# A change to a kernel

A Trainium2 kernel in raw Bass. Each change is traced through the code before it is run; then its result is given, and at the end why.

## The inputs

From the reference program:

~~~python
kernel_name = 'mk_adj_resnorm_d1_adj_r2_1de125'
_drawn_inputs = setup_inputs
def setup_inputs(seed: int=0):
    np.random.seed(seed)
    _w = jnp.asarray
    def _rec_inputs():
        import jax
        import jax.numpy as jnp
        _gk = jax.random.key(seed)
        x = -0.0005207 + 1.001 * jax.random.normal(jax.random.fold_in(_gk, 1), (2048, 256), jnp.float32)
        _a = jax.random.bernoulli(jax.random.fold_in(_gk, 2), 0.0078125, (2048, 2048))
        adj = _a.astype(jnp.int32)
        return (x, adj)
    x, adj = _rec_inputs()
    def _L0_gnn_setup():
        import jax, jax.numpy as jnp
        import numpy as np
        N = 2048
        STATE_DIM = 256
        OUTPUT_DIM = 256
        N_STEPS = 5
        W_STD = 0.02
        def _lin_params(key, out_dim, in_dim):
            W = jax.random.normal(key, (out_dim, in_dim), dtype=jnp.float32) * W_STD
            b = jnp.zeros((out_dim,), dtype=jnp.float32)
            return (W, b)
        key = jax.random.key(seed)
        ks = jax.random.split(key, 10)
        prop_state = jax.random.normal(ks[0], (N, STATE_DIM), dtype=jnp.float32)
        A = jax.random.randint(ks[1], (N, N), 0, 2, dtype=jnp.int64)
        in_W, in_b = _lin_params(ks[2], STATE_DIM, STATE_DIM)
        out_W, out_b = _lin_params(ks[3], STATE_DIM, STATE_DIM)
        r_W, r_b = _lin_params(ks[4], STATE_DIM, 3 * STATE_DIM)
        z_W, z_b = _lin_params(ks[5], STATE_DIM, 3 * STATE_DIM)
        h_W, h_b = _lin_params(ks[6], STATE_DIM, 3 * STATE_DIM)
        o1_W, o1_b = _lin_params(ks[7], STATE_DIM, STATE_DIM)
        o2_W, o2_b = _lin_params(ks[8], OUTPUT_DIM, STATE_DIM)
        return {'prop_state': prop_state, 'A': A, 'in_W': in_W, 'in_b': in_b, 'out_W': out_W, 'out_b': out_b, 'r_W': r_W, 'r_b': r_b, 'z_W': z_W, 'z_b': z_b, 'h_W': h_W, 'h_b': h_b, 'o1_W': o1_W, 'o1_b': o1_b, 'o2_W': o2_W, 'o2_b': o2_b}
    _L0_gnn_all = _L0_gnn_setup()
    _L0_gnn_in = {k: v for k, v in _L0_gnn_all.items() if k in ('in_W', 'in_b', 'out_W', 'out_b', 'r_W', 'r_b', 'z_W', 'z_b', 'h_W', 'h_b', 'o1_W', 'o1_b', 'o2_W', 'o2_b')}
    del _L0_gnn_all
    return {'x': x, 'adj': adj, 'L0_gnn_in_W': _L0_gnn_in['in_W'], 'L0_gnn_in_b': _L0_gnn_in['in_b'], 'L0_gnn_out_W': _L0_gnn_in['out_W'], 'L0_gnn_out_b': _L0_gnn_in['out_b'], 'L0_gnn_r_W': _L0_gnn_in['r_W'], 'L0_gnn_r_b': _L0_gnn_in['r_b'], 'L0_gnn_z_W': _L0_gnn_in['z_W'], 'L0_gnn_z_b': _L0_gnn_in['z_b'], 'L0_gnn_h_W': _L0_gnn_in['h_W'], 'L0_gnn_h_b': _L0_gnn_in['h_b'], 'L0_gnn_o1_W': _L0_gnn_in['o1_W'], 'L0_gnn_o1_b': _L0_gnn_in['o1_b'], 'L0_gnn_o2_W': _L0_gnn_in['o2_W'], 'L0_gnn_o2_b': _L0_gnn_in['o2_b']}
def setup_inputs(seed=0):
    import zlib
    import numpy as np
    out = dict(_drawn_inputs(seed))
    spreads = {'L0_gnn_in_b': (0.0, 0.1),
     'L0_gnn_out_b': (0.0, 0.1),
     'L0_gnn_r_b': (0.0, 0.8),
     'L0_gnn_z_b': (0.0, 0.8),
     'L0_gnn_h_b': (0.0, 0.797),
     'L0_gnn_o1_b': (0.0, 0.1),
     'L0_gnn_o2_b': (0.0, 0.1)}
    factors = {'L0_gnn_r_W': 8.0}
    for name, (base, spread) in spreads.items():
        noise = np.random.default_rng([zlib.crc32(name.encode()), seed]).standard_normal(out[name].shape)
        drawn = base * np.exp(spread * noise) if base else spread * noise
        out[name] = jnp.asarray(drawn.astype(out[name].dtype))
    for name, factor in factors.items():
        out[name] = (out[name] * factor).astype(out[name].dtype)
    return out
~~~

## The kernel

This version passes the check below. Parts that the changes do not touch are left out, as marked.

~~~python
import concourse.bass as bass
from concourse import mybir
from contextlib import ExitStack
F32 = mybir.dt.float32
F16 = mybir.dt.float16
F8 = mybir.dt.float8e4
I32 = mybir.dt.int32
U32 = mybir.dt.uint32
ACT = mybir.ActivationFunctionType
ALU = mybir.AluOpType
AX = mybir.AxisListType.X
RMAX = bass.bass_isa.ReduceOp.max
RADD = bass.bass_isa.ReduceOp.add
P = 128
N = 2048
D = 256
STEPS = 5
FT = D // P
JT = N // P
CW = 512
CH = N // CW
JC = CW // P
# ... lines 23 to 28 left out
LAST = STEPS - 1
# ... lines 30 to 33 left out
LN_EPS = 1e-5
NEWTON = 3
# ... lines 36 to 53 left out
def gnn_program(nc, x, x_t, adj, adj_t, io_w, gate_w, o_w, bias, o2_b, out):
    ctx = ExitStack()
    with ctx:
        def sb(name, shape, dt):
            return ctx.enter_context(nc.sbuf_tensor(name, shape, dt))
        def sem(name):
            return ctx.enter_context(nc.semaphore(name))
        def need(eng, s, value):
            if value > 0:
                eng.wait_ge(s, value)
# ... lines 64 to 115 left out
        ow = deg_words[:, 2 * FT * D:].rearrange("p (k m) -> p k m", k=FT)
        diag_words = sb("diag_words", [P, JT * P // 2], F32)
        b2_all = diag_words[:, 0:D]
        xsum_a = diag_words[:, :]
        tmp = sb("tmp", [P, STG * N], F32)
        stage = tmp[:, :].bitcast(I32).rearrange("p (s n) -> p s n", s=STG)
# ... lines 122 to 145 left out
        ln_st = sb("ln_st", [P, 2 * JC, 6], F32)
        ln_mv = sb("ln_mv", [P, 2 * JC, 2], F32)
        ln_t = sb("ln_t", [P, 6, 2 * JC], F32)
        PX, SIG, PW, OMG, OMGP, UG, UO1, UO2, OM1, OM2, T0, T1, SIGX = [scal[:, i:i + 1] for i in range(13)]
        bank = [ctx.enter_context(nc.psum_tensor(f"bank{i}", [P, CW], F32)) for i in range(8)]
        bank_a, bank_b, bank_c, bank_e, bank_f = bank[0], bank[1], bank[2], bank[3], bank[7]
        gate_bank = bank[4:7]
        pair_banks = ((bank[4], bank[5], bank[6], bank_b), (bank_c, bank_a, bank_e, bank_f),
                      (bank[4], bank[5], bank[6], bank_b))
# ... lines 155 to 195 left out
        s_turn = [[sem(f"s_turn{i}{b}") for b in range(2)] for i in range(3)]
        s_xs, s_xc, s_x22, s_xh, s_xl = sem("s_xs"), sem("s_xc"), sem("s_x22"), sem("s_xh"), sem("s_xl")
        s_o1, s_hid, s_hh, s_hl = sem("s_o1"), sem("s_hid"), sem("s_hh"), sem("s_hl")
        s_o2, s_y, s_ln, s_norm = sem("s_o2"), sem("s_y"), sem("s_ln"), sem("s_norm")
# ... lines 200 to 206 stand in the diff
        def cols(c):
            return slice(c * CW, (c + 1) * CW)
        def feat(f):
            return slice(f * P, (f + 1) * P)
        def part_of(h):
            return slice(h * HW, (h + 1) * HW)
        def last_cols(h):
            return slice((CH - 1) * CW + h * HW, (CH - 1) * CW + (h + 1) * HW)
        def pq_rows(t, c, k):
            return pq[:, c, k, :, :] if t == 0 else pq_late[:, c - 2, k, :, :]
        def paired(t, g):
            return g < 2 or t < LAST
# ... lines 219 to 239 left out
        def rs_before(n):
# ... lines 241 to 244 left out
            return FT * CH + len(RS_ORDER) * pairs + (FT * (c - 2) if t == LAST and c > 2 else 0)
        def state_done(n, f):
            t, c = n // CH, n % CH
            if t == 0 or t == LAST and c >= 2:
# ... lines 249 to 255 left out
        def operand_block(xo, part, mm):
            if xo in (X11, X12):
                return 4 * part + 2 * mm + (1 if xo == X12 else 0)
            if xo == X22:
                return 8 + 10 * part + mm
            return 10 + 10 * part + 2 * (xo - XS1) + mm
        turn_blocks = (slice(0, 8), slice(8, 18), slice(18, 28))
# ... lines 263 to 270 left out
        def wait_turned(eng, f, n):
            for part in ((1, 2) if f else (0,)):
                for b in range(2):
                    need(eng, s_turn[part][b], 16 * turns(n, b))
        def p0_bank(c, f):
            return (2 * FT + 2 * c + f) % 8
# ... lines 277 to 286 stand in the diff
        def final_split_at(c):
            return CH + (0, 1, 4)[c]
        def turned(t, c):
            return {1: (c - 1, 0), 2: (c - 1, 1)} if t == 0 and c > 0 else {}
        def turn_parts(t):
            ns = range(CH * t, CH * (t + 1))
            return [(n, f) for n in ns for f in range(FT)]
        def part_done(n, f):
# ... lines 295 to 304 stand in the diff
        @block.sync
        def _(sp):
            io_v = io_w.rearrange("(k p) m -> p k m", p=P)
            gw_v = gate_w.rearrange("(k p) m -> p k m", p=P)
# ... lines 309 to 313 left out
            sp.dma_start(bias_sb[:, :], bias).then_inc(s_bias, 16)
# ... lines 315 to 326 left out
            for k in range(2 * JT):
# ... lines 328 to 333 left out
                if k in (11, 15, 19, 23):
                    f, part = (k - 11) // 8, (k - 11) // 4 % 2
                    ns = slice(part * N // 2, (part + 1) * N // 2)
# ... lines 337 to 361 left out
            def turn_rows(t):
# ... lines 363 to 367 left out
                for n in range(CH * t, CH * (t + 1)):
                    sp.wait_ge(s_xl, part_done(n, 0))
                    need(sp, s_p4, 4 * t)
# ... lines 371 to 397 left out
            def load_rest(c):
                if c >= 2:
                    sp.wait_ge(s_out[c % 2], 32)
                sp.dma_start(y[:, c % 2, :, :], x_v[:, c * JC:(c + 1) * JC, :]).then_inc(s_xr[c % 2], 16)
            for t in range(1, STEPS):
                if t == LAST:
                    sp.wait_ge(s_xl, 2 * CH * LAST)
                    sp.dma_start(b2_all, o2_b.partition_broadcast(P)).then_inc(s_b2, 16)
                for at in range(4 * (t - 1) + 1, 4 * t + 1):
                    if at == 4 * LAST - 1:
                        sp.wait_ge(s_gate, GT * (CH * LAST + 2))
                        load_rest(0)
                        load_rest(1)
                    if at < 4 * LAST:
                        load_group(at)
                if t < LAST:
# ... lines 414 to 423 left out
        def _(pool):
# ... lines 425 to 451 left out
            pool.wait_ge(s_b2, 16)
            for c in range(CH):
                pool.wait_ge(s_xr[c % 2], 16 * (c // 2 + 1))
# ... lines 455 to 475 stand in the diff
                for k in range(FT):
                    act.wait_ge(s_fold, 3 * d + k + 1)
                    nc.scalar.copy(fold[:, FT * d + k, 0:CW], bank[FT * d + k][:, :])
                act.wait_ge(s_fold, 3 * d + 3)
                nc.scalar.copy(fold[:, FT * d:FT * d + FT, CW:GD],
                               bank[4 + d][:, :].rearrange("p (k m) -> p k m", k=FT)).then_inc(s_fev, 1)
# ... lines 482 to 503 left out
            for c in range(CH):
                for f in range(FT):
                    act.wait_ge(s_q0, 2 * c + f + 1)
                    nc.scalar.activation(pq[:, c, FT + f, 0, :], bank[2 * c + f][:, :], ACT.Copy, scale=PSC * XDOWN) \
                        .then_inc(s_q0h, 1)
            def split_hi(c, at, new, scale=SIGX):
# ... lines 510 to 512 left out
                need(act, s_new, FT * new)
                if at < CH:
                    need(act, s_gate, GT * (at - 2) + 4)
                if at == split_at(LAST, 2):
                    act.wait_ge(s_o1, FT)
                if at == split_at(LAST, 3):
                    act.wait_ge(s_o1, 2 * FT)
                nc.scalar.activation(split[:, c % 2, 0, :, :], state_t[:, :, cols(c)], ACT.Identity, scale=scale) \
                    .then_inc(s_sph, 1)
            def state_hi(t, p):
                act.wait_ge(s_new, FT * (CH * (t - 1) + 2 * p + 2))
                act.wait_ge(s_gate, GT * pair_at(t, p))
                nc.scalar.activation(sop[:, Y11:Y22, 0, :], state_t[:, :, cols(2 * p)], ACT.Identity, scale=SIGX)
                nc.scalar.activation(sop[:, Y22, 0, :], state_t[:, 1, cols(2 * p + 1)], ACT.Identity, scale=SIGX) \
                    .then_inc(s_soph, 1)
                act.wait_ge(s_ts, 4 * pair_index(t, p) + 4)
                nc.scalar.activation(sop[:, YT1:, 0, :], state_sums_at, ACT.Identity, scale=SIGX).then_inc(s_soph, 1)
# ... lines 530 to 532 left out
            def rows_hi(n, f):
# ... lines 534 to 537 left out
                if f == 0:
                    act.wait_ge(s_new, state_done(at, 0))
                    for part in range(3):
                        need(act, s_turn[part][turn_slot(n)], 16 * turns(n - 1, turn_slot(n)))
# ... lines 542 to 544 left out
                    nc.scalar.activation(turn[:, 0:4 * P], new[:, 0, :], ACT.Identity, scale=SIGX).then_inc(s_xh, 1)
# ... lines 546 to 548 left out
            def rows_hi_x22(n):
                c = turn_chunk(n)
                act.wait_ge(s_new, state_done(n - n % CH + c, 1))
                nc.scalar.activation(turn_slots[turn_slot(n)][:, 8 * P:10 * P].rearrange("p (m n) -> p m n", m=2),
                                     state_t[:, 1, cols(c)].rearrange("p (m e n) -> p e m n", m=2, e=2)[:, 1],
                                     ACT.Identity, scale=SIGX).then_inc(s_x22, 1)
            def rows_hi_sums(n):
                act.wait_ge(s_xs, n + 1)
                act.wait_ge(s_x22, n + 1)
                nc.scalar.activation(turn_slots[turn_slot(n)][:, 10 * P:18 * P], row_sum_words(n), ACT.Identity,
                                     scale=SIGX).then_inc(s_xh, 1)
            def gate_act(n, gi):
                dst = (r_buf, z_buf, h_buf)[gi // FT]
                act.wait_ge(s_gate, GT * n + gi + 1)
                if gi < 2 * FT:
                    need(act, s_new, FT * n if n > CH and n % CH == 2 else FT * n + gi % FT - 1)
                nc.scalar.activation(dst[:, gi % FT, :], gate_bank[gi % 3][:, :],
                                     ACT.Tanh if gi >= 2 * FT else ACT.Sigmoid,
                                     bias=bias_sb[:, 4 + gi:5 + gi], scale=UG).then_inc(s_act, 1)
            def reset_hi(n, f):
                act.wait_ge(s_rs, FT * n + f + 1)
                nc.scalar.activation(rs16[:, 0, f, :], r_buf[:, f, :], ACT.Identity, scale=SIGX).then_inc(s_rsh, 1)
            def seed(n, c, gi):
                need(act, s_act, GT * n if n == CH * LAST + 2 and gi < 3 else GT * n + gi - 2)
                if n == CH * LAST + 2 and gi == 0:
                    act.wait_ge(s_hid, FT + 1)
                if n == CH * LAST + 2 and gi in (1, 2):
                    act.wait_ge(s_y, JC + (4 if gi == 1 else 2))
                nc.scalar.activation(gate_bank[gi % 3][:, :], deg[:, 0, cols(c)], ACT.Identity,
                                     scale=vdeg[:, 0, gi:gi + 1]).then_inc(s_c0, 1)
            def gates(t, c):
                n = CH * t + c
                moves = turned(t, c)
                for gi in range(2 * FT if n == CH * STEPS - 1 else GT):
# ... lines 583 to 585 left out
                    elif c < CH - 1:
# ... lines 587 to 593 left out
                    if t < LAST and c == CH - 1 and gi == 4:
# ... lines 595 to 601 left out
                    if t == LAST and c == CH - 1 and gi == 0:
                        split_hi(2, final_split_at(2), n, SIG)
                    if t == LAST and c == CH - 1 and gi == 2:
                        head_act(2)
            def last_act(i):
# ... lines 607 to 609 left out
                nc.scalar.activation(h_buf[:, f, part_of(h)], gate_bank[gi % 3][:, part_of(h)], ACT.Tanh,
                                     bias=bias_sb[:, 4 + gi:5 + gi], scale=UG).then_inc(s_qact, 1)
            def last_split_hi(i):
                h, f = QUARTERS[i]
                act.wait_ge(s_qnew, i + 1)
                nc.scalar.activation(split[:, 1, 0, f, part_of(h)], state_t[:, f, last_cols(h)], ACT.Identity,
                                     scale=SIG).then_inc(s_finh, 1)
            def last_hidden(i):
                h, m = QUARTERS[i]
                act.wait_ge(s_o1, FT * (CH - 1) + i + 1)
                nc.scalar.activation(hid[:, m, part_of(h)], last_hidden_bank(h, m)[:, part_of(h)], ACT.Tanh,
                                     bias=bias_sb[:, 10 + m:11 + m], scale=UO1).then_inc(s_hid, 1)
                act.wait_ge(s_hid, FT * (CH - 1) + i + 1)
# ... lines 623 to 631 stand in the diff
                    nc.scalar.activation(hid[:, m, :], hidden_bank(c, m)[:, :], ACT.Tanh,
                                         bias=bias_sb[:, 10 + m:11 + m], scale=UO1).then_inc(s_hid, 1)
            def copy_p1(t, g):
                act.wait_ge(s_p1, 4 * (t - 1) + g + 1)
                need(act, s_yl, y_before(t, g))
# ... lines 637 to 641 left out
            def y_hi(t, g, name):
# ... lines 643 to 645 left out
                elif name == "y22":
                    act.wait_ge(s_y22, at + 1)
                elif name == "y12":
                    act.wait_ge(s_y12, at + 1)
                elif name == "y21":
                    act.wait_ge(s_y21, at + 1)
                elif name == "t1":
                    act.wait_ge(s_d1, at + 1)
                elif name == "t2":
                    act.wait_ge(s_d2, at + 1)
                elif name == "t3":
# ... lines 657 to 666 left out
                nc.scalar.activation(y_dst(t, g, name)[:, 0, :], src, ACT.Copy, scale=PSC).then_inc(s_yh, 1)
# ... lines 668 to 693 left out
            def pair_seed(t, p, gate, s):
# ... lines 695 to 701 left out
                elif gate == 1:
# ... lines 703 to 705 left out
                row, scale = pair_term(p, gate, s, 0)
                nc.scalar.activation(pair_banks[gate][s][:, :], row, ACT.Identity, scale=scale).then_inc(s_c0, 1)
            def pair_copy(t, p, gate):
# ... lines 709 to 712 left out
                need(act, s_g22, unit)
# ... lines 714 to 717 left out
            def pair_act(t, p, gate, i):
# ... lines 719 to 726 left out
                nc.scalar.activation(h_pair[s] if gate == 2 else slot, slot, ACT.Tanh if gate == 2 else ACT.Sigmoid,
                                     bias=bias_sb[:, 4 + gi:5 + gi], scale=UG).then_inc(s_act, 1)
            def pair_reset_hi(t, p, name):
# ... lines 730 to 743 left out
                nc.scalar.activation(dst, src, ACT.Identity, scale=SIGX).then_inc(s_rsh, 1)
# ... lines 745 to 779 left out
            def p0_hi(c, f):
                act.wait_ge(s_p0, 2 * c + f + 1)
                nc.scalar.activation(pq[:, c, f, 0, :], bank[p0_bank(c, f)][:, :], ACT.Copy, scale=PSC * XDOWN) \
                    .then_inc(s_p0h, 1)
            for k in range(JT + 1, 2 * JT):
                cast_rows(k)
                if JT + 3 <= k < JT + 3 + CH:
                    c = k - JT - 3
                    act.wait_ge(s_dg, c + 1)
                    nc.scalar.copy(deg[:, 0, cols(c)], bank[p0_bank(1, 1)][:, :]).then_inc(s_deg_in, 1)
# ... lines 790 to 795 left out
            def degrees_even(c):
                act.wait_ge(s_dg, CH + c + 1)
                nc.scalar.copy(deg[:, 1, cols(c)], bank[4 + c][:, :]).then_inc(s_deg_even, 1)
# ... lines 799 to 813 left out
            for t in range(1, STEPS):
# ... lines 815 to 822 left out
                if t < LAST:
# ... lines 824 to 845 left out
            last_act(3)
            last_hidden(0)
            last_split_hi(3)
# ... lines 849 to 862 stand in the diff
            def link(ins):
                chain[0] += 1
                ins.then_inc(s_sc, 1)
# ... lines 866 to 874 left out
            link(nc.vector.tensor_scalar(PX.bitcast(U32), T0.bitcast(U32), EXP_BITS, None, ALU.bitwise_and))
# ... lines 876 to 886 left out
            for d in range(2):
# ... lines 888 to 892 left out
                nc.vector.scalar_tensor_tensor(v_part[:, d, :], gw[:, FT * d + 1, :],
                                               bias_sb[:, FT * d + 1:FT * d + 2], v_part[:, d, :],
                                               ALU.mult, ALU.add).then_inc(s_vpart, 1)
# ... lines 896 to 903 left out
            link(nc.vector.tensor_scalar(PW.bitcast(U32), T1.bitcast(U32), EXP_BITS, None, ALU.bitwise_and))
# ... lines 905 to 908 left out
            def split_raw(done, dst, src, scale):
                nc.vector.tensor_scalar(dst[0], src, scale, None, ALU.mult).then_inc(s_wh, 1)
                dve.wait_ge(s_wh, done)
                nc.vector.scalar_tensor_tensor(dst[1], src, scale, dst[0], ALU.mult, ALU.subtract).then_inc(s_wl, 1)
# ... lines 913 to 957 left out
            for d in range(2):
                for m in range(GT):
                    part = v_part[:, d, feat(m)]
# ... lines 961 to 1005 left out
            for c in (1, 3):
                dve.wait_ge(s_dg, CH + c + 1)
                nc.vector.tensor_copy(deg[:, 1, cols(c)], bank[4 + c][:, :]).then_inc(s_deg_odd, 1)
# ... lines 1009 to 1022 left out
            def row_sums(n):
# ... lines 1024 to 1037 left out
                nc.vector.tensor_tensor(s1, b21, b22, ALU.add).then_inc(s_xc, 1)
# ... lines 1039 to 1043 left out
            def degree_part(n, c, gi):
                slot = gate_bank[gi % 3][:, :]
                dve.wait_ge(s_c0, GT * n + gi + 1)
                nc.vector.scalar_tensor_tensor(slot, deg[:, 1, cols(c)], vdeg[:, 1, gi:gi + 1], slot,
                                               ALU.mult, ALU.add).then_inc(s_c1, 1)
# ... lines 1049 to 1070 left out
            def gates(t, c):
# ... lines 1072 to 1091 left out
                if t == LAST and c == CH - 1:
# ... lines 1093 to 1115 left out
                if t == LAST and c == CH - 1:
                    head_split(2)
                keep_part(n, c, 1)
                if t == LAST and c == CH - 1:
# ... lines 1120 to 1129 left out
                if c == CH - 1 and t < LAST:
                    rows_lo(n, 0)
                update(n, c, 1)
                if c == CH - 1 and t < LAST:
# ... lines 1134 to 1138 left out
            def last_update(i):
                h, f = QUARTERS[i]
                z, r = z_buf[:, f, part_of(h)], r_buf[:, f, part_of(h)]
                dve.wait_ge(s_qact, i + 1)
                nc.vector.tensor_tensor(z, z, h_buf[:, f, part_of(h)], ALU.mult).then_inc(s_qzh, 1)
                dve.wait_ge(s_qzh, i + 1)
                dve.wait_ge(s_keep, FT * (CH * STEPS - 1) + f + 1)
                nc.vector.tensor_tensor(state_t[:, f, last_cols(h)], z, r, ALU.subtract).then_inc(s_qnew, 1)
            def last_split_lo(i):
                h, f = QUARTERS[i]
                dve.wait_ge(s_finh, i + 1)
                nc.vector.scalar_tensor_tensor(split[:, 1, 1, f, part_of(h)], state_t[:, f, last_cols(h)], SIG,
                                               split[:, 1, 0, f, part_of(h)], ALU.mult, ALU.subtract) \
                    .then_inc(s_finl, 1)
            def last_hidden_lo(i):
                h, m = QUARTERS[i]
# ... lines 1155 to 1187 stand in the diff
                    dve.wait_ge(s_hid, k)
                    nc.vector.tensor_scalar(hid16[:, m, 0, :], hid[:, m, :], TOP, None, ALU.mult).then_inc(s_hh, 1)
                    dve.wait_ge(s_hh, k)
                    nc.vector.scalar_tensor_tensor(hid16[:, m, 1, :], hid[:, m, :], TOP, hid16[:, m, 0, :],
                                                   ALU.mult, ALU.subtract).then_inc(s_hl, 1)
            ln_chain = [0]
            def ln_link(ins):
                ln_chain[0] += 1
                ins.then_inc(s_ln, 1)
                dve.wait_ge(s_ln, ln_chain[0])
            def statistics(c, j):
                dve.wait_ge(s_y, JC * c + j + 1)
                return nc.vector.bn_stats(ln_st[:, (JC if c == CH - 1 else 0) + j, :], y[:, c % 2, j, :])
            def residual_rows(c, js):
                dve.wait_ge(s_xb, c + 1)
                for i, j in enumerate(js):
# ... lines 1204 to 1206 left out
                    nc.vector.scalar_tensor_tensor(rows, head_rows(c, j), UO2, rows, ALU.mult, ALU.add) \
                        .then_inc(s_y, 1)
                    if i > 0:
                        statistics(c, js[i - 1])
                ln_link(statistics(c, js[-1]))
            def residual(c):
                residual_rows(c, range(JC))
            def add_rows(c, js):
                dve.wait_ge(s_xb, c + 1)
                for j in js:
                    dve.wait_ge(s_o2, 2 * c + 1 + (j if c == CH - 1 else j // 2))
                    rows = y[:, c % 2, j, :]
                    nc.vector.scalar_tensor_tensor(rows, head_rows(c, j), UO2, rows, ALU.mult, ALU.add) \
                        .then_inc(s_y, 1)
            def aggregate(js):
                for j in js:
                    last = nc.vector.bn_aggr(ln_mv[:, j, :], ln_st[:, j, :])
                ln_link(last)
            def inverse_root(n):
                var, a, b, r = [ln_t[:, i, 0:n] for i in range(4)]
                ln_link(nc.vector.tensor_scalar(var, ln_mv[:, 0:n, 1], LN_EPS, None, ALU.add))
                ln_link(nc.vector.tensor_scalar(a.bitcast(U32), var.bitcast(U32), 1, None, ALU.logical_shift_right))
                ln_link(nc.vector.tensor_scalar(r.bitcast(I32), a.bitcast(I32), -1.0, float(0x5F3759DF),
                                                ALU.mult, ALU.add))
                for _ in range(NEWTON):
# ... lines 1232 to 1250 stand in the diff
                                            ln_t[:, 3, at + j:at + j + 1], ALU.subtract, ALU.mult).then_inc(s_norm, 1)
            def layer_norm(c):
                aggregate(range(JC))
                inverse_root(JC)
                normalize(c, 0, range(JC))
            def sums_u(t, g):
# ... lines 1257 to 1259 left out
                need(dve, s_yl, y_before(t, g))
# ... lines 1261 to 1264 left out
                nc.vector.tensor_tensor(sum_u, bank_b[:, :], sum_1, ALU.add).then_inc(s_sumu, 1)
            def sums_v(t, g):
# ... lines 1267 to 1269 left out
                nc.vector.tensor_tensor(sum_v, bank_e[:, :], sum_u, ALU.add).then_inc(s_u4, 1)
            def y_sum(t, g, name):
                at = 4 * (t - 1) + g
                if name == "y22":
                    dve.wait_ge(s_p7, at + 1)
                    dve.wait_ge(s_u4, at + 1)
                    nc.vector.tensor_tensor(sum_1, bank_f[:, :], sum_v, ALU.add).then_inc(s_y22, 1)
                elif name == "y12":
                    dve.wait_ge(s_p3, at + 1)
                    dve.wait_ge(s_y22, at + 1)
                    nc.vector.tensor_tensor(sum_v, bank_c[:, :], sum_v, ALU.add).then_inc(s_y12, 1)
                elif name == "y21":
                    dve.wait_ge(s_p4, at + 1)
                    dve.wait_ge(s_u4, at + 1)
                    nc.vector.tensor_tensor(sum_u, bank_f[:, :], sum_u, ALU.add).then_inc(s_y21, 1)
                elif name == "t3":
# ... lines 1286 to 1289 left out
                elif name == "t1":
# ... lines 1291 to 1294 left out
                    elif t > 1:
                        dve.wait_ge(s_xl, 2 * CH * t)
                    nc.vector.tensor_tensor(y_sum_at(g, "t1"), sum_v, bank_a[:, :], ALU.subtract).then_inc(s_d1, 1)
                elif name == "t2":
# ... lines 1299 to 1337 left out
            def state_weights():
# ... lines 1339 to 1345 left out
                nc.vector.tensor_tensor(s1, a21, a22, ALU.add).then_inc(s_ssum, 1)
# ... lines 1347 to 1362 left out
            def weight_sums(d):
# ... lines 1364 to 1367 left out
                nc.vector.tensor_tensor(s1, a21, a22, ALU.add).then_inc(s_wsum, 1)
# ... lines 1369 to 1445 left out
            def pair_degree(t, p, gate, s):
                slot = pair_banks[gate][s][:, :]
                row, scale = pair_term(p, gate, s, 1)
                dve.wait_ge(s_c0, GT * pair_at(t, p) + 4 * gate + s + 1)
                nc.vector.scalar_tensor_tensor(slot, row, scale, slot, ALU.mult, ALU.add).then_inc(s_c1, 1)
            def pair_sum_u(t, p, gate):
# ... lines 1452 to 1456 left out
                nc.vector.tensor_tensor(sum_b, slots[1][:, :], sum_a, ALU.add).then_inc(s_gu, 1)
            def pair_sum_12(t, p, gate):
# ... lines 1459 to 1461 left out
                nc.vector.tensor_tensor(slots[1][:, :], slots[2][:, :], sum_b, ALU.add).then_inc(s_g12, 1)
            def pair_sum_22(t, p, gate):
                unit, slots = pair_unit(t, p, gate), pair_banks[gate]
                dve.wait_ge(s_gp7, unit + 1)
                nc.vector.tensor_tensor(sum_a, slots[3][:, :], sum_b, ALU.add).then_inc(s_gv, 1)
                dve.wait_ge(s_gv, unit + 1)
                nc.vector.tensor_tensor(slots[2][:, :], slots[2][:, :], sum_a, ALU.add).then_inc(s_g22, 1)
# ... lines 1469 to 1575 left out
            for t in range(1, STEPS):
# ... lines 1577 to 1587 left out
                if t < LAST:
# ... lines 1589 to 1607 left out
                    gates(t, 3)
            add_rows(CH - 1, range(JC // 2))
            add_rows(CH - 1, range(JC // 2, JC))
            for j in range(JC):
# ... lines 1612 to 1620 stand in the diff
                wide = [(bank[FT * d + k][:, :], k, 0, CW) for k in range(FT)]
                narrow = [(bank[4 + d][:, k * D:(k + 1) * D], k, CW, GD) for k in range(FT)]
                order = [(p, ct) for ct in range(FT) for p in wide] + [(p, ct) for p in narrow for ct in range(FT)]
                for (dst, k, lo, hi), ct in order:
# ... lines 1625 to 1629 left out
            def adj_mm(dst, adj8, j, part, f, c):
                return nc.tensor.matmul(dst[:, :], state_n[:, j, part, feat(f)], adj8[:, j, cols(c)],
                                        start=j == 0 and part == 0, stop=j == JT - 1 and part == 1)
            pe.wait_ge(s_fev, 1)
            for j in range(JQ):
# ... lines 1635 to 1639 left out
                for b in (0, 1, 2, 3, 4, 5, 6, 7):
# ... lines 1641 to 1644 left out
                    for part in range(2):
                        adj_mm(bank[b], a8, j, part, b % 2, b // 2)
            pe.wait_ge(s_snl, JT)
            pe.wait_ge(s_cast, JT)
            for c in range(CH):
                for f in range(FT):
                    for j in range(JQ, JT):
                        for part in range(2):
                            last = adj_mm(bank[2 * c + f], a8, j, part, f, c)
                    last.then_inc(s_q0, 1)
            def spread_degrees(d, c, dst):
                nc.tensor.matmul(dst[:, :], ones[:, :], diag[d][:, c * JC:(c + 1) * JC, :],
                                 start=True, stop=True).then_inc(s_dg, 1)
            late_c, late_f = 1, 1
            late_bank = bank[p0_bank(late_c, late_f)]
            pe.wait_ge(s_const, 2)
            for j in range(JQ):
                pe.wait_ge(s_cast, JT + j + 1)
                for c in (2, 3, 0, 1):
                    for f in range(FT):
# ... lines 1665 to 1669 left out
                        for part in range(2):
                            adj_mm(bank[p0_bank(c, f)], at8, j, part, f, c)
# ... lines 1672 to 1677 left out
                if j == DEG_ROWS - 1:
                    pe.wait_ge(s_deg_in, CH)
                    for i in range(DEG_ROWS):
                        for part in range(2):
                            adj_mm(late_bank, at8, i, part, late_f, late_c)
            pe.wait_ge(s_cast, 2 * JT)
            for c in range(CH):
                for f in range(FT):
                    for j in range(JQ, JT):
                        for part in range(2):
                            last = adj_mm(bank[p0_bank(c, f)], at8, j, part, f, c)
                    last.then_inc(s_p0, 1)
                    if c == 2 and f == 1:
                        pe.wait_ge(s_diag, 2)
                        for i in range(CH):
                            pe.wait_ge(s_p0h, i + 1)
                            pe.wait_ge(s_p0l, i + 1)
                            spread_degrees(1, i, bank[4 + i])
            def product(dst, at, xo, mo, pairs, first=True, final=True):
                pe.wait_ge(s_place[mo], 16 * (at + 1))
                for m in pairs:
                    for part in range(2):
                        last = nc.tensor.matmul(dst[:, :], xop[:, m // 2, operand_block(xo, part, m % 2), :],
                                                place8[:, mo, m, :],
                                                start=first and m == pairs[0] and part == 0,
                                                stop=final and m == pairs[-1] and part == 1,
# ... lines 1704 to 1841 left out
            def pair_gate(t, p, gate):
# ... lines 1843 to 1863 left out
                for s in PAIR_ORDER[gate]:
# ... lines 1865 to 1867 left out
                    elif s == 1:
                        pe.wait_ge(s_g12, unit + 1)
                        pair_product(t, p, gate, slots[1], "y22", block_sum(4), final=True).then_inc(s_gate, 2)
                    elif s == 3:
                        pe.wait_ge(s_g21, unit + 1)
                        pair_product(t, p, gate, slots[3], "t4", block(1, 1), final=True).then_inc(s_gate, 1)
            def head_hidden(c):
                if c == 1:
                    pe.wait_ge(s_y, JC)
# ... lines 1877 to 1887 left out
            def head_out(c):
                if 0 < c:
                    pe.wait_ge(s_y, JC * c)
                for j in range(JC):
                    for k in range(FT):
                        if j == 0:
                            pe.wait_ge(s_hl, FT * c + k + 1)
                        for wp, xp in PASSES:
                            last = nc.tensor.matmul(head_rows(c, j), hid16[:, k, xp, j * P:(j + 1) * P],
                                                    o16[:, k, wp, D:2 * D],
                                                    start=k == 0 and (wp, xp) == PASSES[0] and j % 2 == 0,
                                                    stop=k == FT - 1 and (wp, xp) == PASSES[-1],
                                                    skip_group_check=True)
                    if j % 2:
                        last.then_inc(s_o2, 1)
            def last_gate(i):
# ... lines 1904 to 1909 left out
                for k in (2, 3, 0, 1, 4, 5):
                    if k >= 2 * FT:
                        pe.wait_ge(s_rsl, rs_before(n) + k - 2 * FT + 1)
                    for wp, xp in PASSES:
                        rhs = pq_rows(LAST, CH - 1, k)[:, xp, part_of(h)] if k < 2 * FT else \
# ... lines 1915 to 1918 left out
            def last_hidden(h):
                for k in range(FT):
                    pe.wait_ge(s_finl, FT * h + k + 1)
                    for m in range(FT):
# ... lines 1923 to 1925 left out
                                                    start=k == 0 and (wp, xp) == PASSES[0],
                                                    stop=k == FT - 1 and (wp, xp) == PASSES[-1],
                                                    skip_group_check=True)
                        if k == FT - 1:
                            last.then_inc(s_o1, 1)
            def last_out(h):
                if h == 1:
                    pe.wait_ge(s_qact, len(QUARTERS))
                for k in range(FT):
                    pe.wait_ge(s_hl, FT * (CH - 1 + h) + k + 1)
                    for j in range(h * JC // 2, (h + 1) * JC // 2):
                        for wp, xp in PASSES:
                            last = nc.tensor.matmul(head_rows(CH - 1, j), hid16[:, k, xp, j * P:(j + 1) * P],
                                                    o16[:, k, wp, D:2 * D],
# ... lines 1940 to 1944 left out
            def gates(t, c):
                for gi in range(GT):
                    if t == LAST and c == CH - 1 and gi >= 2 * FT:
                        break
# ... lines 1949 to 1956 stand in the diff
            for t in range(1, STEPS):
                first_group(t)
                group(t, 1)
# ... lines 1960 to 1963 left out
                if t < LAST:
                    for gate in range(3):
                        pair_gate(t, 1, gate)
                else:
                    gates(t, 2)
# ... lines 1969 to 1974 stand in the diff
                last_out(h)
def kernel(x, adj, L0_gnn_in_W, L0_gnn_in_b, L0_gnn_out_W, L0_gnn_out_b, L0_gnn_r_W, L0_gnn_r_b, L0_gnn_z_W,
           L0_gnn_z_b, L0_gnn_h_W, L0_gnn_h_b, L0_gnn_o1_W, L0_gnn_o1_b, L0_gnn_o2_W, L0_gnn_o2_b):
# ... lines 1978 to 1983 left out
    arrays = {
# ... lines 1985 to 1991 left out
        "bias": np.concatenate([np.asarray(b).reshape(FT, P).T for b in biases], axis=1),
# ... lines 1993 to 1998 left out
    out = nc.dram_tensor("out", (N, D), F32, kind="ExternalOutput").ap()
# ... lines 2000 to 2002 left out
~~~

## The check

Each version is built for the chip and then run in the instruction-level simulator with its race detector on. The run must end, and the outputs must be finite and agree with the reference within bounds. A version can fail by a data race, a semaphore race, a deadlock, NaN or inf, wrong values, a read of memory that it has not written, or a refusal by the build. The simulator fills memory that was never written with NaN and refuses most reads of bytes that still belong to an earlier tile.

## Change 1, to the kernel above

~~~diff
--- before.py
+++ after.py
@@ -200,7 +200,7 @@
         s_var, s_root, s_rstd, s_norm_a = sem("s_var"), sem("s_root"), sem("s_rstd"), sem("s_norm_a")
         s_finh, s_finl = sem("s_finh"), sem("s_finl")
         s_qgate, s_qact, s_qzh, s_qnew = sem("s_qgate"), sem("s_qact"), sem("s_qzh"), sem("s_qnew")
-        s_qhh, s_pool = sem("s_qhh"), sem("s_pool")
+        s_qhh = sem("s_qhh")
         s_xr = [sem("s_xr0"), sem("s_xr1")]
         s_xb = sem("s_xb")
         s_out = [sem("s_out0"), sem("s_out1")]
@@ -277,10 +277,10 @@
         def hidden_bank(c, m):
             return bank[m] if c == 2 else bank[4 + m]
         def last_hidden_bank(h, m):
-            return bank[((4, 7), (2, 3))[h][m]]
+            return bank[((4, 7), (0, 1))[h][m]]
         def head_rows(c, j):
             if c == CH - 1:
-                return bank[(0, 1, 5, 6)[j]][:, 0:D]
+                return bank[(4, 7, 5, 6)[j]][:, 0:D]
             return bank[2 + j // 2 if c == 2 else 6 - j // 2][:, (j % 2) * D:(j % 2 + 1) * D]
         def split_at(t, c):
             return c if t == 0 else CH + c
@@ -295,10 +295,14 @@
             return 2 * CH * (n // CH) + turn_parts(n // CH).index((n, f)) + 1
         def store_rows(sp, c):
             for h in range(2):
-                if c < 2 or (c == CH - 1 and h == 0):
-                    sp.wait_ge(s_norm, JC * min(c, 2) + 2 * h + 2)
+                if c < 2:
+                    sp.wait_ge(s_norm, JC * c + 2 * h + 2)
+                elif c == CH - 1:
+                    sp.wait_ge(s_norm, 2 * JC + 1 + 2 * h + 2)
                 else:
-                    sp.wait_ge(s_norm_a, 2 * h + 2 if c == 2 else JC + 2)
+                    sp.wait_ge(s_norm_a, 2 + h)
+                    if h == 1:
+                        sp.wait_ge(s_norm, 2 * JC + 1)
                 sp.dma_start(out.rearrange("(j p) f -> p j f", p=P)[:, c * JC + 2 * h:c * JC + 2 * h + 2, :],
                              y[:, c % 2, 2 * h:2 * h + 2, :]).then_inc(s_out[c % 2], 16)
         block = ctx.enter_context(nc.Block())
@@ -455,21 +459,6 @@
                 for j in range(JC):
                     last = nc.gpsimd.tensor_tensor(y[:, c % 2, j, :], y[:, c % 2, j, :], b2_all, ALU.add)
                 last.then_inc(s_xb, 1)
-            var, a, b, r, mr = [ln_t[:, i, 0:JC] for i in range(5)]
-            pool.wait_ge(s_var, 1)
-            for i in range(NEWTON):
-                need(pool, s_pool, 4 * i)
-                nc.gpsimd.tensor_tensor(a, r, r, ALU.mult).then_inc(s_pool, 1)
-                pool.wait_ge(s_pool, 4 * i + 1)
-                nc.gpsimd.tensor_tensor(b, a, var, ALU.mult).then_inc(s_pool, 1)
-                pool.wait_ge(s_pool, 4 * i + 2)
-                nc.gpsimd.tensor_scalar(a, b, -0.5, 1.5, ALU.mult, ALU.add).then_inc(s_pool, 1)
-                pool.wait_ge(s_pool, 4 * i + 3)
-                nc.gpsimd.tensor_tensor(r, a, r, ALU.mult).then_inc(s_pool, 1)
-            pool.wait_ge(s_pool, 4 * NEWTON)
-            nc.gpsimd.tensor_tensor(b, ln_mv[:, 0:JC, 0], r, ALU.mult).then_inc(s_pool, 1)
-            pool.wait_ge(s_pool, 4 * NEWTON + 1)
-            nc.gpsimd.tensor_scalar(mr, b, -1.0, None, ALU.mult).then_inc(s_rstd, 1)
         @block.scalar
         def _(act):
             def fold_out(d):
@@ -623,9 +612,8 @@
                 nc.scalar.activation(hid16[:, m, 0, part_of(h)], hid[:, m, part_of(h)], ACT.Copy, scale=TOP) \
                     .then_inc(s_qhh, 1)
             def normalize_act(c, j):
-                at = j if c == CH - 2 else JC + j
-                nc.scalar.activation(y[:, c % 2, j, :], y[:, c % 2, j, :], ACT.Identity, scale=ln_t[:, 3, at:at + 1],
-                                     bias=ln_t[:, 4, at:at + 1]).then_inc(s_norm_a, 1)
+                nc.scalar.activation(y[:, c % 2, j, :], y[:, c % 2, j, :], ACT.Identity, scale=ln_t[:, 3, j:j + 1],
+                                     bias=ln_t[:, 4, j:j + 1]).then_inc(s_norm_a, 1)
             def head_act(c):
                 for m in range(FT):
                     act.wait_ge(s_o1, FT * c + m + 1)
@@ -849,14 +837,11 @@
             last_hidden(1)
             last_hidden(2)
             last_hidden(3)
+            act.wait_ge(s_var, 1)
+            nc.scalar.activation(ln_t[:, 5, :], ln_t[:, 0, :], ACT.Sqrt).then_inc(s_root, 1)
             act.wait_ge(s_rstd, 1)
-            for j in range(JC):
+            for j in range(JC - 1):
                 normalize_act(CH - 2, j)
-            act.wait_ge(s_var, 2)
-            nc.scalar.activation(ln_t[:, 5, JC:], ln_t[:, 0, JC:], ACT.Sqrt).then_inc(s_root, 1)
-            act.wait_ge(s_rstd, 2)
-            for j in range(JC // 2, JC):
-                normalize_act(CH - 1, j)
         @block.vector
         def _(dve):
             chain = [0]
@@ -1155,33 +1140,24 @@
                 dve.wait_ge(s_qhh, i + 1)
                 nc.vector.scalar_tensor_tensor(hid16[:, m, 1, part_of(h)], hid[:, m, part_of(h)], TOP,
                                                hid16[:, m, 0, part_of(h)], ALU.mult, ALU.subtract).then_inc(s_hl, 1)
-            def first_root():
-                var, a, r = [ln_t[:, i, 0:JC] for i in (0, 1, 3)]
-                ln_link(nc.vector.tensor_scalar(var, ln_mv[:, 0:JC, 1], LN_EPS, None, ALU.add))
-                ln_link(nc.vector.tensor_scalar(a.bitcast(U32), var.bitcast(U32), 1, None, ALU.logical_shift_right))
-                nc.vector.tensor_scalar(r.bitcast(I32), a.bitcast(I32), -1.0, float(0x5F3759DF), ALU.mult, ALU.add) \
-                    .then_inc(s_var, 1)
             def last_updates():
+                for i in range(3):
+                    last_update(i)
+                    last_split_lo(i)
+                last_update(3)
                 add_rows(2, range(JC // 2))
+                last_split_lo(3)
+                add_rows(2, range(JC // 2, JC))
                 statistics(2, 0)
                 statistics(2, 1)
-                add_rows(2, range(JC // 2, JC))
+                last_hidden_lo(0)
                 statistics(2, 2)
                 stats = statistics(2, 3)
-                last_update(0)
+                last_hidden_lo(1)
                 ln_link(stats)
                 aggregate(range(JC))
-                last_split_lo(0)
-                first_root()
-                last_update(1)
-                last_split_lo(1)
-                last_update(2)
-                last_split_lo(2)
-                last_update(3)
-                last_hidden_lo(0)
-                last_split_lo(3)
-                for i in range(1, 4):
-                    last_hidden_lo(i)
+                last_hidden_lo(2)
+                last_hidden_lo(3)
             def head_split(c):
                 for m in range(FT):
                     k = FT * c + m + 1
@@ -1232,19 +1208,17 @@
                     ln_link(nc.vector.tensor_tensor(a, r, r, ALU.mult))
                     ln_link(nc.vector.scalar_tensor_tensor(b, a, -0.5, var, ALU.mult, ALU.mult))
                     ln_link(nc.vector.scalar_tensor_tensor(r, b, 1.5, r, ALU.add, ALU.mult))
-            def variance(part):
-                js = slice(part * JC, (part + 1) * JC)
-                nc.vector.tensor_scalar(ln_t[:, 0, js], ln_mv[:, js, 1], LN_EPS, None, ALU.add).then_inc(s_var, 1)
-            def inverse_root_by_act(part):
-                js = slice(part * JC, (part + 1) * JC)
-                var, a, b, r, mr, root = [ln_t[:, i, js] for i in range(6)]
-                dve.wait_ge(s_var, part + 1)
-                dve.wait_ge(s_root, part)
+            def variance():
+                nc.vector.tensor_scalar(ln_t[:, 0, :], ln_mv[:, :, 1], LN_EPS, None, ALU.add).then_inc(s_var, 1)
+            def inverse_root_by_act():
+                var, a, b, r, mr, root = [ln_t[:, i, :] for i in range(6)]
+                dve.wait_ge(s_var, 1)
+                dve.wait_ge(s_root, 1)
                 ln_link(nc.vector.reciprocal(r, root))
                 ln_link(nc.vector.tensor_tensor(a, r, r, ALU.mult))
                 ln_link(nc.vector.scalar_tensor_tensor(b, a, -0.5, var, ALU.mult, ALU.mult))
                 ln_link(nc.vector.scalar_tensor_tensor(r, b, 1.5, r, ALU.add, ALU.mult))
-                nc.vector.scalar_tensor_tensor(mr, ln_mv[:, js, 0], -1.0, r, ALU.mult, ALU.mult).then_inc(s_rstd, 1)
+                nc.vector.scalar_tensor_tensor(mr, ln_mv[:, :, 0], -1.0, r, ALU.mult, ALU.mult).then_inc(s_rstd, 1)
             def normalize(c, at, js):
                 for j in js:
                     nc.vector.tensor_scalar(y[:, c % 2, j, :], y[:, c % 2, j, :], ln_mv[:, at + j, 0:1],
@@ -1612,9 +1586,10 @@
                 last = statistics(CH - 1, j)
             ln_link(last)
             aggregate(range(JC, 2 * JC))
-            variance(1)
-            inverse_root_by_act(1)
-            normalize(CH - 1, JC, range(JC // 2))
+            variance()
+            inverse_root_by_act()
+            normalize(CH - 2, 0, (JC - 1,))
+            normalize(CH - 1, JC, range(JC))
         @block.tensor
         def _(pe):
             for d in range(2):
@@ -1949,8 +1924,6 @@
                     gate_tile(t, c, gi)
                     if t == LAST and c == CH - 1 and gi == 2:
                         head_hidden(2)
-                    if t == LAST and c == CH - 1 and gi == 3:
-                        head_out(2)
             pe.wait_ge(s_wl, 4)
             for c in range(CH):
                 gates(0, c)
@@ -1969,6 +1942,7 @@
                     gates(t, 3)
             for i in range(len(QUARTERS)):
                 last_gate(i)
+            head_out(2)
             for h in range(2):
                 last_hidden(h)
             for h in range(2):
~~~

### Trace

1. Hunks in the diff's order.
- The semaphore `s_pool` goes; `s_qhh` stays.
- `last_hidden_bank` for h=1 moves from banks 2,3 to banks 0,1. `head_rows(3, j)` moves from banks 0,1,5,6 to banks 4,7,5,6.
- `store_rows` takes new counts on `s_norm` and `s_norm_a`.
- Pool's Newton block goes, with its increments of `s_pool` and `s_rstd`.
- ACT's `normalize_act` indexes `ln_t` by j. ACT's tail is one Sqrt over all 8 columns of `ln_t`, then three rows of chunk 2.
- DVE: `first_root` goes, `last_updates` is reordered, `variance` and `inverse_root_by_act` work on 8 columns, and `normalize` also takes row 3 of chunk 2 and all four rows of chunk 3.
- PE: `head_out(2)` moves from gate gi 3 to after the `last_gate` loop.

2. Removed waits. Pool waited on `s_var` 1 and on `s_pool`, and raised `s_rstd`. Now `variance()` raises `s_var` to 1, ACT waits 1 and raises `s_root` to 1, DVE waits `s_root` 1, and the `mr` instruction raises `s_rstd` to 1. No printed line still needs `s_var` 2, `s_rstd` 2 or `s_pool`.

3. Store counts. Chunks 0 and 1 give `s_norm` 8. `normalize(CH - 2, 0, (JC - 1,))` gives 9, and chunk 3 gives 10 to 13. `store_rows(2)` h=0 needs rows 0,1: `s_norm_a` 2. h=1 needs rows 2,3: `s_norm_a` 3 and `s_norm` 9. Chunk 3 waits 8+1+2=11 and 13. All values are reached and cover the stored rows.

4. Columns of `ln_t`. It is [P, 6, 8]. Chunk 2's means and variances are aggregated at columns 0..3 by `aggregate(range(JC))`, and chunk 3's at 4..7 by `aggregate(range(JC, 2 * JC))`. Both are `ln_link`ed before `variance()`. `normalize(2, 0, (3,))` reads column 3 and `normalize(3, 4, ...)` reads 4..7. ACT reads columns 0..2 of rows 3 and 4, after `s_rstd`. Each column has a writer first. ACT scale and bias as [P,1] operands are legal, and Sqrt is on ScalarE.

5. Could the DVE reorder deadlock? PE runs the four `last_gate`, then `head_out(2)`, then `last_hidden(0)` and `last_hidden(1)`. DVE runs update and split 0..2, then `last_update(3)`, then `add_rows(2, 0..1)`, which waits `s_o2` 5. That comes from `head_out(2)`, whose `s_hl` 5 and 6 come from `head_split(2)`, earlier on DVE. `last_split_lo(3)` follows and needs `s_finh` 4. ACT reaches that after its `last_hidden(0)`, which needs `s_o1` 7 from PE's `last_hidden(0)`. PE needs only `s_finl` 2 for that, from splits 0 and 1, already passed. PE's `last_hidden(1)` needs `s_finl` 4 and follows. ACT's order of `last_act` and the first splits is left out (lines 824 to 845); no cycle shows in the printed part.

6. Banks 2,3 in `head_out(2)`. `head_rows(2, j)` uses banks 2,3, which the h=1 hidden product no longer writes. DVE reads them in `add_rows(2)` after `s_o2`, and nothing printed writes them later.

7. Banks 0,1 for `last_hidden(1)` on PE. They held `hidden_bank(2, m)`, read by the Tanh of ACT's `head_act(2)`. `head_out(2)`, ahead on PE, waits `s_hl` 5 and 6. `head_split` raises those after `dve.wait_ge(s_hid, k)`, which follows the Tanh. That closes the overwrite.

8. Banks 5,6 for `last_out(1)`. They held the last candidate gates, read by `last_act`. The line `pe.wait_ge(s_qact, len(QUARTERS))` precedes the writes, so all four reads are complete.

9. Banks 4,7 for `last_out(0)`. Now `head_rows(3, 0)` is bank 4 and `head_rows(3, 1)` is bank 7. The hidden product of half 0 is also in banks 4 (m=0) and 7 (m=1). Its readers are ACT `last_hidden(0)`, on bank 4, and `last_hidden(1)`, on bank 7, both through the Tanh from `last_hidden_bank(h, m)[:, part_of(h)]`. (QUARTERS is not printed; `s_finl` counts of FT*h+k+1 make it half-major.) Does `last_out(0)` await both?
- At k=0: `pe.wait_ge(s_hl, FT * (CH - 1 + h) + k + 1)` gives 2*3+0+1 = 7.
- Then `for j in range(h * JC // 2, (h + 1) * JC // 2)` runs j=0 into bank 4 and j=1 into bank 7, both before the k=1 wait for 8.
- `s_hl` 7 is raised by `last_hidden_lo(0)`, after `s_qhh` 1, which ACT raises at the end of `last_hidden(0)`. This covers the read of bank 4.
- The bank 7 read belongs to ACT's `last_hidden(1)`, whose completion reaches PE through `s_hid`/`s_qhh` 2 and `s_hl` 8 only. PE has not awaited 8 when it writes bank 7.

10. Could another path order the bank 7 write? PE's `last_hidden(1)` before it waits `s_finl` 4. That comes from `last_split_lo(3)`, behind `s_finh` 4, behind ACT `last_split_hi(3)`. In ACT's tail that split stands before `last_hidden(1)`: `last_hidden(0)`, `last_split_hi(3)`, `last_hidden(1)`. So it says nothing of the Tanh on bank 7. DVE between `last_split_lo(3)` and `last_hidden_lo(0)` has `add_rows` waits on `s_xb` and `s_o2` and statistics waits on `s_y`; none comes from ACT's `last_hidden(1)`. `last_out(0)` has no `s_qact` wait, since that is under `h == 1`, and it would not cover the Tanh anyway.

11. Do the accesses overlap? `head_rows` is `[:, 0:D]`, columns 0..255 of bank 7. The Tanh reads `part_of(0)`, columns 0..HW-1, with HW apparently CW/2 = 256. Even disjoint columns would be one bank and quadrant, which the Trainium skill's PSUM page says collide when TensorE writes and ScalarE reads together. Before the change these rows went to banks 0 and 1, so the k-outer loop met no live hidden bank. Now the k=0 matmul can overwrite the m=1 hidden pre-activation.

12. Weighing. Semaphore counts, `ln_t` columns and store waits close. The fault is the PE write to bank 7 under `s_hl` 7 against ACT's read in `last_hidden(1)`. In timing the Tanh may well start first, since DVE has statistics before `last_hidden_lo(0)`, so values could come out right; the ordering is nonetheless absent and a race detector should report it. No earlier fault was found. The forecast is a data race on PSUM bank 7.

Verdict before the run: it fails with a data race (chance of passing: 15 in 100).

### Result

The version failed with a data race.

~~~text
PsumBankConflict: PSUM bank conflict (core 0): PE WRITE(bank7) and the earlier Activation READ(bank7) both use PSUM bank 7, partitions 0-31, and nothing orders them: the earlier instruction is Activation instruction #615 and engine PE is only synchronized with Activation instructions through #614.
Prior Instruction I-2109 : ACT Activation wait:S[s_o1]>=8 out=[dt.float32@pq_words_set+512:[[8192, 128], [1, 256]]] in=[dt.float32@bank7_set:[[512, 128], [1, 256]], dt.float32@bias_sb_set+11:[[12, 128], [1, 1]], dt.float32@scal_set+6:[[13, 128], [1, 1]], 0] func=ActivationFunctionType.Tanh  update:S[s_hid]++1
Current Instruction I-10095 :  PE Matmult out=[dt.float32@bank7_set:[[512, 128], [1, 256]]] in=[dt.float16@o16_set+256:[[2048, 128], [1, 256]], dt.float16@pq_words_set+2176:[[16384, 128], [1, 128]]] start_tensor_calc=True stop_tensor_calc=False tile_size=(128, 128) tile_position=(0, 0) 
~~~

## Trying a fix

Step 9 found this. Activation #615 (I-2109) is the Tanh on bank 7 that raises `s_hid` to 8; the PE's `s_hl` 7 covers Activation only through #614. I-10095 writes `head_rows(3, 1)` there. `last_out(0)` must await `s_hid` 8; its bank 5,6 half already waits `s_qact`.

~~~diff
--- before.py
+++ after.py
@@ -1905,4 +1905,6 @@
                             last.then_inc(s_o1, 1)
             def last_out(h):
+                if h == 0:
+                    pe.wait_ge(s_hid, FT * CH)
                 if h == 1:
                     pe.wait_ge(s_qact, len(QUARTERS))
~~~

The count is FT * CH = 8, raised by the Tanh of ACT's `last_hidden(1)`, so both reads of banks 4 and 7 precede the writes. That Tanh needs `s_o1` 8 from PE instructions ahead of the wait, so no cycle appears. Increment 9 follows ACT's own wait for 8, so it cannot race. The remaining risk is a second conflict hidden behind this one, in the moved banks or the left-out lines. Chance of passing: 88 in 100.

The patched version passed the check.

The run confirms that waiting for `s_hid` 8 ends the conflict, and the check reports no deadlock or second fault behind it; the patched version was not run on a chip. The patch cures the fault and keeps the new banks. It also holds row 0's k=0 matmuls in bank 4 until the bank 7 Tanh ends; a wait before j=1 would spare them. "must await `s_hid` 8" is too strong: awaiting `s_hl` 8 before k=0 would also do.

## Why change 1 failed

A PSUM bank may take a new product in a quadrant only after the completion of its last reader there has reached PE. That rule comes from the message and the code. Before the change these rows used banks 0 and 1, away from the live hidden banks of half 0, so the count awaited at k=0 was enough.

The Trainium skill's PSUM page says that TensorE writing a bank and quadrant while ScalarE reads it raises a collision error and can spoil the read. A chip could also overwrite the pre-activation first; that was not run.

The trace in hindsight. Steps 9 and 10 decided it, and both hold. Recounted: `s_hl` 7 and 8, `s_o1` 7 and 8, `s_norm` 9, 11 and 13 all hold. The message confirms the guess in step 9 that QUARTERS puts half 0, m=1 second, and HW = 256 in step 11. Step 5 left ACT's order in unprinted lines; the later pass shows no deadlock in the patched version, whose order there is the same. Step 8 still applies, since the patch leaves banks 5 and 6 to `last_out(1)` and its `s_qact` wait.

To carry over. When output rows are moved into PSUM banks that just held another product, check that some wait ahead of the first write to each bank covers that bank's last reader, and at which count; in a k-outer loop like this one the k=0 pass writes every bank before the k=1 wait.
